# A change to a kernel

A Trainium2 kernel in Tile. Each change is traced through the code before it is run; then its result is given, and at the end why.

## The inputs

The reference program's inputs, by name, type and shape:

~~~text
L0_attn_x: float32 [2, 2048, 256]
L0_attn_lambdas: float32 [6, 1, 1, 256]
L0_attn_k_A: float32 [256, 64]
L0_attn_k_B: float32 [64, 256]
L0_attn_g_A: float32 [256, 128]
L0_attn_g_B: float32 [128, 256]
L0_attn_w_A: float32 [256, 64]
L0_attn_w_B: float32 [64, 256]
L0_attn_w_miu: float32 [1, 1, 256]
L0_attn_a_A: float32 [256, 64]
L0_attn_a_B: float32 [64, 256]
L0_attn_a_time: float32 [1, 1, 256]
L0_attn_x_A: float32 [256, 192]
L0_attn_x_B: float32 [6, 32, 256]
L0_attn_x_miu: float32 [1, 1, 256]
L0_attn_x_time: float32 [4, 64]
L0_attn_gn_gamma: float32 [256]
L0_attn_gn_beta: float32 [256]
L0_attn_rW: float32 [256, 256]
L0_attn_kW: float32 [256, 256]
L0_attn_vW: float32 [256, 256]
L0_attn_oW: float32 [256, 256]
L0_ffn_wi: float32 [1024, 256]
L0_ffn_bi: float32 [1024]
L0_ffn_wo: float32 [256, 1024]
L0_ffn_bo: float32 [256]
L0_ffn_lora_A: float32 [8, 16, 256]
L0_ffn_lora_B: float32 [8, 1024, 16]
L0_ffn_gate_w: float32 [8, 256]
L0_ffn_gate_b: float32 [8]
~~~

## The kernel

This version passes the check below.

~~~python
import math
from contextlib import ExitStack
import concourse.bass as bass
import concourse.tile as tile
from concourse import mybir
from concourse.masks import make_identity
from concourse._compat import with_exitstack
F32 = mybir.dt.float32
U8 = mybir.dt.uint8
AF = mybir.ActivationFunctionType
ALU = mybir.AluOpType
AX = mybir.AxisListType
P = 128
B, T, C = 2, 2048, 256
H, HS = 4, 64
DFF, E, R = 1024, 8, 16
L = 64
SUP = 256
NK = SUP // (B * L)
NCH = SUP // L
LEVELS = [1, 2, 4, 8, 16, 32]
LMAX = LEVELS[-1]
LN_EPS = 1e-5
GN_EPS = 1e-5 * H
DW = 66
LOG_TINY = -87.3365
CV = {"lam": 0, "x_miu": 6, "w_miu": 7, "a_time": 8, "x_time": 9}
@with_exitstack
def timemix_gated_by_lora_experts(ctx: ExitStack, tc: tile.TileContext, a: dict, out: bass.AP):
    nc = tc.nc
    PS = bass.MemoryType.PSUM
    const = ctx.enter_context(tc.tile_pool(name="const", bufs=1))
    wp = ctx.enter_context(tc.tile_pool(name="weights", bufs=1))
    hold = ctx.enter_context(tc.tile_pool(name="hold", bufs=1))
    sb2 = ctx.enter_context(tc.tile_pool(name="sb2", bufs=2))
    sb1 = ctx.enter_context(tc.tile_pool(name="sb1", bufs=1))
    ps_f = ctx.enter_context(tc.tile_pool(name="ps_f", bufs=4, space=PS))
    ps_inv = ctx.enter_context(tc.tile_pool(name="ps_inv", bufs=1, space=PS))
    ps_ch = ctx.enter_context(tc.tile_pool(name="ps_ch", bufs=1, space=PS))
    def psf(name):
        return ps_f.tile([P, 512], F32, tag="f", name=name)
    def t512(tag, name, bufs=None):
        return sb2.tile([P, 2, SUP], F32, tag=tag, name=name, bufs=bufs)
    ctx.enter_context(tc.manual_schedule(engines={mybir.EngineType.PE}))
    columns = [0]
    def matmul(out, lhsT, rhs, **kw):
        n = math.prod(rhs.shape[1:])
        side_by_side = (2 if lhsT.shape[0] <= 64 else 1) * (2 if lhsT.shape[1] <= 64 else 1)
        columns[0] += max(n, lhsT.shape[1]) // side_by_side
        nc.tensor.matmul(out, lhsT, rhs, **kw)
    def transpose(out, in_):
        columns[0] += P // 2
        nc.tensor.transpose(out, in_, ident)
    xin = a["x"].rearrange("(b n k p) c -> b n p k c", b=B, k=NK, p=L)
    xout = out.rearrange("b (n k p) c -> b n p k c", k=NK, p=L)
    NBLK = B * T // SUP
    xs_t = {}
    def half(b):
        return slice(L * b, L * b + L)
    def load_x(i):
        if i < NBLK and i not in xs_t:
            t = sb2.tile([P, NK, C], F32, tag="x", name=f"x{i}", bufs=4)
            for b in range(B):
                nc.sync.dma_start(out=t[half(b)], in_=xin[b, i])
            xs_t[i] = t
    load_x(0)
    cvec = const.tile([P, 2, 10], F32, name="cvec")
    nc.sync.dma_start(out=cvec, in_=a["cvec"].rearrange("(m p) j -> p m j", p=P))
    gateb = const.tile([P, E], F32, name="gateb")
    nc.sync.dma_start(out=gateb, in_=a["gate_b"].partition_broadcast(P))
    def weight(name, rows=P):
        src = a[name]
        k, n = src.shape[0] // rows, src.shape[1]
        t = wp.tile([rows, k, n], F32, name=f"w_{name}")
        nc.sync.dma_start(out=t, in_=src.rearrange("(k p) n -> p k n", p=rows))
        return t
    xA = weight("x_A")
    xB = weight("x_B", 96)
    lgT = weight("lgT")
    wkA = weight("wkA")
    wkB = weight("wkB")
    rWT = weight("rWT")
    kWT = weight("kWT")
    wiT = weight("wiT")
    lBT = weight("lBT")
    load_x(1)
    aA = weight("a_A")
    aB = wp.tile([P, C], F32, name="w_a_B")
    for b in range(2):
        nc.sync.dma_start(out=aB[half(b)], in_=a["a_B"])
    gA = weight("g_A")
    vWT = weight("vWT")
    gB = weight("g_B")
    woT = weight("woT")
    oWT = weight("oWT")
    biT = const.tile([P, DFF // P], F32, name="biT")
    nc.sync.dma_start(out=biT, in_=a["bi"].rearrange("(k p) -> p k", p=P), allow_slow_non_contiguous=True)
    gamma = const.tile([P, C], F32, name="gamma")
    nc.sync.dma_start(out=gamma, in_=a["gn_gamma"].partition_broadcast(P))
    beta = const.tile([P, C], F32, name="beta")
    nc.sync.dma_start(out=beta, in_=a["gn_beta"].partition_broadcast(P))
    bo2 = const.tile([P, C], F32, name="bo2")
    nc.sync.dma_start(out=bo2, in_=a["bo"].partition_broadcast(P))
    nc.vector.tensor_scalar(bo2, bo2, 2.0, None, ALU.mult)
    ident = const.tile([P, P], F32, name="ident")
    make_identity(nc, ident)
    eye = const.tile([P, L], F32, name="eye")
    for b in range(B):
        nc.vector.tensor_copy(eye[half(b)], ident[half(b), half(b)])
    ones = const.tile([P, P], F32, name="ones")
    nc.gpsimd.memset(ones, 1.0)
    lower = const.tile([P, E, E], F32, name="lower")
    nc.gpsimd.memset(lower, 1.0)
    nc.gpsimd.affine_select(out=lower, in_=lower, compare_op=ALU.is_gt, fill=0.0, base=0,
                            pattern=[[1, E], [-1, E]], channel_multiplier=0)
    mask = const.tile([P, len(LEVELS), LMAX], U8, name="mask")
    maskT = const.tile([P, len(LEVELS), LMAX], U8, name="maskT")
    def constants():
        yield "F"
        for t in STbuf:
            nc.gpsimd.memset(t, 0.0)
        for t in Dbuf + M1buf:
            nc.vector.memset(t, 0.0)
            yield "F"
        for m, second in ((mask, 0), (maskT, 1)):
            mf = hold.tile([P, len(LEVELS) * LMAX], F32, name=f"mf{second}")
            nc.gpsimd.memset(mf, 1.0)
            for li, h in enumerate(LEVELS):
                n, lo = LMAX // h, second * h
                for b in range(B):
                    mv = mf[half(b), li * LMAX : (li + 1) * LMAX].rearrange("p (n h) -> p n h", h=h)
                    nc.gpsimd.affine_select(out=mv, in_=mv, compare_op=ALU.is_ge, fill=0.0, base=-lo,
                                            pattern=[[-2 * h, n], [0, h]], channel_multiplier=1)
                    nc.gpsimd.affine_select(out=mv, in_=mv, compare_op=ALU.is_ge, fill=0.0, base=lo + h - 1,
                                            pattern=[[2 * h, n], [0, h]], channel_multiplier=-1)
                if li % 2:
                    yield "F"
            nc.vector.tensor_copy(m, mf.rearrange("p (l c) -> p l c", c=LMAX))
        yield None
    def mask_of(m, li, h, k):
        n = LMAX // h
        v = m[:, li, :].rearrange("p (n h) -> p n h", h=h)
        return v.unsqueeze(1).broadcast_to([P, k, n, h])
    def runs(ap, h, which):
        d = len(ap.shape)
        if d == 2:
            return ap.rearrange("p (n w h) -> p n w h", w=2, h=h)[:, :, which, :]
        return ap.rearrange("p m (n w h) -> p m n w h", w=2, h=h)[:, :, :, which, :]
    xtsel = const.tile([P, 2, H], F32, name="xtsel")
    nc.gpsimd.memset(xtsel, 0.0)
    for c in range(2):
        for par in range(2):
            rows = slice(64 * par, 64 * par + 64)
            nc.vector.tensor_copy(xtsel[rows, c, 2 * c + par : 2 * c + par + 1],
                                  cvec[rows, c, CV["x_time"] : CV["x_time"] + 1])
    def cv(name, c, j=0):
        k = CV[name] + j
        return cvec[:, c, k : k + 1]
    Dbuf = [hold.tile([P, 2, 8 * NK, DW], F32, name=f"D{j}") for j in range(2)]
    M1buf = [hold.tile([P, NK * H, L], F32, name=f"M1_{j}") for j in range(2)]
    STbuf = [hold.tile([P, 2, B, L], F32, name=f"ST_{j}") for j in range(2)]
    first = hold.tile([P, 2, NCH, L], F32, name="first")
    nc.gpsimd.memset(first, 0.0)
    xT_last = [first]
    data = {}
    state = [0]
    count = {"M1": 0}
    def take(bufs, kind):
        count[kind] += 1
        return bufs[count[kind] % len(bufs)]
    def normed(i):
        q = data[i] = {}
        load_x(i + 1)
        xt = q["x"] = xs_t.pop(i)
        st = sb1.tile([P, NK, 6], F32, tag="bst", name=f"bst{i}")
        mv = sb1.tile([P, NK, 2], F32, tag="bmv", name=f"bmv{i}")
        for k in range(NK):
            nc.vector.bn_stats(st[:, k, :], xt[:, k, :])
            nc.vector.bn_aggr(mv[:, k, :], st[:, k, :])
        rstd = sb1.tile([P, NK], F32, tag="rstd", name=f"rstd{i}")
        nc.vector.tensor_scalar(rstd, mv[:, :, 1], LN_EPS, None, ALU.add)
        nc.scalar.activation(rstd, rstd, AF.Sqrt)
        nc.vector.reciprocal(rstd, rstd)
        xn = q["xn"] = sb1.tile([P, 2, SUP], F32, tag="xn", name=f"xn{i}")
        for k in range(NK):
            nc.vector.tensor_scalar(xn[:, k, :], xt[:, k, :], mv[:, k, 0:1], rstd[:, k : k + 1],
                                    ALU.subtract, ALU.mult)
    def turned(i):
        q = data[i]
        xTp = psf(f"xTp{i}").rearrange("p (c t) -> p c t", c=2)
        for c in range(2):
            for k in range(NK):
                transpose(xTp[:, c, k * P : (k + 1) * P], q["xn"][:, k, c * P : (c + 1) * P])
        xT = q["xT"] = sb2.tile([P, 2, SUP], F32, tag="xT", name=f"xT{i}", bufs=3)
        nc.scalar.copy(xT, xTp)
        dx = q["dx"] = sb1.tile([P, 2, SUP], F32, tag="dx", name=f"dx{i}")
        xj = xT.rearrange("p c (j t) -> p c j t", t=L)
        dj = dx.rearrange("p c (j t) -> p c j t", t=L)
        xm_, dm = xT.rearrange("p c (j t) -> p (c j) t", t=L), dx.rearrange("p c (j t) -> p (c j) t", t=L)
        nc.gpsimd.tensor_sub(dm[:, :, 1:], xm_[:, :, 0 : L - 1], xm_[:, :, 1:])
        nc.gpsimd.tensor_sub(dj[:, :, B:, 0:1], xj[:, :, 0 : NCH - B, L - 1 : L], xj[:, :, B:, 0:1])
        before = xT_last[0]
        nc.gpsimd.tensor_sub(dj[:, :, 0:B, 0:1], before[:, :, NCH - B :, L - 1 : L], xj[:, :, 0:B, 0:1])
        xT_last[0] = xj
        xm = q["xm"] = sb1.tile([P, 2, SUP], F32, tag="xm", name=f"xm{i}")
        for c in range(2):
            nc.vector.scalar_tensor_tensor(xm[:, c, :], dx[:, c, :], cv("x_miu", c), xT[:, c, :],
                                           ALU.mult, ALU.add)
    def front(i):
        yield "F"
        if i == 0:
            normed(0)
            turned(0)
        q = data[i]
        xT, xm, dx = q["xT"], q["xm"], q["dx"]
        lgp = psf(f"lgp{i}")[:, : NK * (P + E)].rearrange("p (k r) -> p k r", k=NK)
        for k in range(NK):
            for c in range(2):
                matmul(lgp[:, k, :], xT[:, c, k * P : (k + 1) * P], lgT[:, c, :], start=(c == 0), stop=(c == 1))
        lg = sb1.tile([P, NK, E], F32, tag="lg", name=f"lg{i}")
        nc.vector.tensor_tensor(lg, lgp[:, :, P:], gateb.unsqueeze(1).broadcast_to([P, NK, E]), ALU.add)
        low = q["low"] = sb2.tile([P, NK, P], F32, tag="low", name=f"low{i}")
        nc.scalar.copy(low, lgp[:, :, 0:P])
        yield "F"
        mixp = psf(f"mixp{i}").rearrange("p (m t) -> p m t", m=2)
        for m in range(2):
            for c in range(2):
                matmul(mixp[:96, m, :], xA[:, c, m * 96 : (m + 1) * 96], xm[:, c, :],
                       start=(c == 0), stop=(c == 1))
        mix = sb1.tile([96, 2, SUP], F32, tag="mix", name=f"mix{i}")
        nc.scalar.activation(mix, mixp[:96], AF.Tanh)
        mx = sb1.tile([P, NK], F32, tag="mx", name=f"mx{i}")
        nc.vector.tensor_reduce(mx, lg, AX.X, ALU.max)
        for k in range(NK):
            nc.vector.tensor_scalar(lg[:, k, :], lg[:, k, :], mx[:, k : k + 1], LOG_TINY,
                                    ALU.subtract, ALU.max)
        ex = sb1.tile([P, NK, E], F32, tag="ex", name=f"ex{i}")
        nc.scalar.activation(ex, lg, AF.Exp)
        gt = sb1.tile([P, NK, E, E], F32, tag="gt", name=f"gt{i}")
        ge = sb1.tile([P, NK, E, E], F32, tag="ge", name=f"ge{i}")
        other = lg.unsqueeze(2).broadcast_to([P, NK, E, E])
        own = lg.unsqueeze(3).broadcast_to([P, NK, E, E])
        nc.vector.tensor_tensor(gt, other, own, ALU.is_gt)
        nc.vector.tensor_tensor(ge, other, own, ALU.is_ge)
        nc.vector.tensor_tensor(ge, ge, lower.unsqueeze(1).broadcast_to([P, NK, E, E]), ALU.mult)
        nc.vector.tensor_tensor(gt, gt, ge, ALU.max)
        rank = sb1.tile([P, NK, E], F32, tag="rank", name=f"rank{i}")
        nc.vector.tensor_reduce(rank, gt, AX.X, ALU.add)
        oh = q["oh"] = sb2.tile([P, NK, 2, E], F32, tag="oh", name=f"oh{i}")
        for s in range(2):
            nc.vector.tensor_scalar(oh[:, :, s, :], rank, float(s), None, ALU.is_equal)
        den = sb1.tile([P, NK], F32, tag="den", name=f"den{i}")
        nc.vector.tensor_reduce(den, ex, AX.X, ALU.add)
        nc.vector.reciprocal(den, den)
        nc.vector.scalar_tensor_tensor(ex, rank, 2.0, ex, ALU.is_lt, ALU.mult)
        vsum = q["vsum"] = sb2.tile([P, NK], F32, tag="vsum", name=f"vsum{i}")
        nc.vector.tensor_reduce(vsum, ex, AX.X, ALU.add)
        nc.vector.tensor_tensor(vsum, vsum, den, ALU.mult)
        def mixed(*groups):
            mp = [psf(f"miu{i}_{g}").rearrange("p (c t) -> p c t", c=2) for g in groups]
            for c in range(2):
                for g, p in zip(groups, mp):
                    r0, m = 32 * (g % 3), g // 3
                    matmul(p[:, c, :], xB[r0 : r0 + 32, m, c * P : (c + 1) * P], mix[r0 : r0 + 32, m, :],
                           start=True, stop=True)
            xds = []
            for g, p in zip(groups, mp):
                xd = t512("ta", f"xd{i}_{g}", 6)
                for c in range(2):
                    nc.vector.scalar_tensor_tensor(xd[:, c, :], p[:, c, :], cv("lam", c, g), dx[:, c, :],
                                                   ALU.add, ALU.mult)
                nc.gpsimd.tensor_add(xd, xd, xT)
                xds.append(xd)
            return xds
        def project(w, src, name):
            p = psf(name).rearrange("p (c t) -> p c t", c=2)
            for co in range(2):
                for c in range(2):
                    matmul(p[:, co, :], w[:, c, co * P : (co + 1) * P], src[:, c, :],
                           start=(c == 0), stop=(c == 1))
            return p
        AR = q["AR"] = sb2.tile([P, 2, 516], F32, tag="AR", name=f"AR{i}", bufs=3)
        BK = q["BK"] = sb2.tile([P, 2, 2 * SUP], F32, tag="BK", name=f"BK{i}", bufs=3)
        rv = AR[:, 1, 1:513].rearrange("p (c t) -> p c t", c=2)
        av = AR[:, 0, 0:512].rearrange("p (c t) -> p c t", c=2)
        bv = BK[:, 0, :].rearrange("p (c t) -> p c t", c=2)
        kv = BK[:, 1, :].rearrange("p (c t) -> p c t", c=2)
        yield "M"
        xw, xk = mixed(1, 2)
        yield "M"
        xr, xa = mixed(0, 4)
        yield "F"
        wkp = psf(f"wkp{i}")[:, :SUP]
        for c in range(2):
            for j, src in ((0, xw), (1, xk)):
                matmul(wkp[half(j), :], wkA[:, c, half(j)], src[:, c, :], start=(c == 0), stop=(c == 1))
        wk = sb1.tile([P, SUP], F32, tag="wk", name=f"wk{i}")
        nc.scalar.activation(wk, wkp, AF.Tanh)
        aap = psf(f"aap{i}")[:, :P]
        for c in range(2):
            for j in range(2):
                matmul(aap[half(j), :], aA[:, c, :], xa[:, c, j * P : (j + 1) * P], start=(c == 0), stop=(c == 1))
        aa = sb1.tile([P, P], F32, tag="aa", name=f"aa{i}")
        nc.scalar.copy(aa, aap)
        yield "F"
        nc.scalar.copy(rv, project(rWT, xr, f"rp{i}"))
        yield "F"
        kp = ps_ch.tile([P, 2, 512], F32, tag="ch", name=f"kp{i}")
        for co in range(2):
            for c in range(2):
                matmul(kp[:, co, 0:SUP], kWT[:, c, co * P : (co + 1) * P], xk[:, c, :], start=(c == 0), stop=False)
        zp = psf(f"zp{i}").rearrange("p (c t) -> p c t", c=2)
        for co in range(2):
            for dst, j in ((zp[:, co, :], 0), (kp[:, co, 0:SUP], 1)):
                matmul(dst, wkB[half(j), 0, co * P : (co + 1) * P], wk[half(j), :], start=(j == 0), stop=True)
        agp = [psf(f"agp{i}")[:, 0 : 2 * P].rearrange("p (c t) -> p c t", c=2), kp[:, :, SUP : SUP + P]]
        for co in range(2):
            for j in range(2):
                matmul(agp[j][:, co, :], aB[half(j), co * P : (co + 1) * P], aa[half(j), :], start=True, stop=True)
        kp = kp[:, :, 0:SUP]
        kraw = sb1.tile([P, 2, SUP], F32, tag="kraw", name=f"kraw{i}")
        nc.scalar.copy(kraw, kp)
        ksq = sb1.tile([P, 2, SUP], F32, tag="ksq", name=f"ksq{i}")
        nc.scalar.activation(ksq, kp, AF.Square)
        dec = q["dec"] = sb2.tile([P, 2 * SUP], F32, tag="dec", name=f"dec{i}")
        dec3 = dec.rearrange("p (c t) -> p c t", c=2)
        for co in range(2):
            nc.scalar.activation(dec3[:, co, :], zp[:, co, :], AF.Sigmoid, bias=cv("w_miu", co))
        ag = sb1.tile([P, 2, SUP], F32, tag="ag", name=f"ag{i}")
        for co in range(2):
            for j in range(2):
                nc.scalar.activation(ag[:, co, j * P : (j + 1) * P], agp[j][:, co, :], AF.Sigmoid,
                                     bias=cv("a_time", co))
        nc.gpsimd.tensor_add(ksq[:, 0, :], ksq[:, 0, :], ksq[:, 1, :])
        nc.vector.tensor_scalar(dec, dec, 2.0**-114, math.exp(-0.5), ALU.max, ALU.mult)
        yield "M"
        xg, xv = mixed(5, 3)
        yield "F"
        ssp = psf(f"ssp{i}")[:, :SUP]
        matmul(ssp, ones, ksq[:, 0, :], start=True, stop=True)
        rn = sb1.tile([P, SUP], F32, tag="rn", name=f"rn{i}")
        nc.vector.tensor_scalar(rn, ssp, 1e-24, None, ALU.max)
        nc.vector.reciprocal(rn, rn)
        yield "F"
        ggp = psf(f"ggp{i}")[:, :SUP]
        for c in range(2):
            matmul(ggp, gA[:, c, :], xg[:, c, :], start=(c == 0), stop=(c == 1))
        gg = q["gg"] = sb2.tile([P, SUP], F32, tag="gg", name=f"gg{i}", bufs=3)
        nc.scalar.activation(gg, ggp, AF.Tanh)
        nc.scalar.activation(rn, rn, AF.Sqrt)
        sq = t512("ta", f"sq{i}", 6)
        nc.scalar.activation(sq, dec3, AF.Sqrt)
        kn = t512("ta", f"kn{i}", 6)
        nc.gpsimd.tensor_mul(kn, kraw, rn.unsqueeze(1).broadcast_to([P, 2, SUP]))
        nc.scalar.mul(av, kn, -1.0)
        nc.vector.scalar_tensor_tensor(bv, ag, 2.0, kn, ALU.mult, ALU.mult)
        nc.gpsimd.tensor_mul(kv, kn, sq)
        yield "F"
        vp = psf(f"vp{i}").rearrange("p (k c) -> p k c", k=NK)
        for k in range(NK):
            for c in range(2):
                matmul(vp[:, k, :], xv[:, c, k * P : (k + 1) * P], vWT[:, c, :],
                       start=(c == 0), stop=(c == 1))
        V = q["V"] = sb2.tile([P, NK, C], F32, tag="V", name=f"V{i}", bufs=3)
        nc.scalar.copy(V, vp)
        rk = t512("ta", f"rk{i}", 6)
        nc.gpsimd.tensor_mul(rk, kn, rv)
        if i + 1 < NBLK:
            normed(i + 1)
            yield "F"
            turned(i + 1)
        yield "F"
        bop = psf(f"bop{i}")[:, : NK * H].rearrange("p (k h) -> p k h", h=H)
        for k in range(NK):
            for c in range(2):
                matmul(bop[:, k, :], rk[:, c, k * P : (k + 1) * P], xtsel[:, c, :],
                       start=(c == 0), stop=(c == 1))
        bon = q["bon"] = sb2.tile([P, NK * H], F32, tag="bon", name=f"bon{i}", bufs=3)
        nc.vector.tensor_copy(bon, bop.rearrange("p k h -> p (k h)"))
        yield None
    def levels(i):
        q = data[i]
        AR, BK = q["AR"], q["BK"]
        D = q["D"] = Dbuf[i % 2]
        X = sb1.tile([P, NK * H, L], F32, tag="X", name=f"X{i}")
        Z = q["Z"] = sb2.tile([P, NK * H, L], F32, tag="Z", name=f"Z{i}")
        def blocks():
            for k in range(NK):
                for pair in range(2):
                    for b in range(B):
                        for par in range(2):
                            yield k, pair, b, par, half(par), ((pair * NK + k) * B + b) * L
        def products(li, h):
            levp = [psf(f"lev{i}_{h}_{par}").rearrange("p (m q n h) -> p m q n h", m=4 * NK, q=2, h=h)
                    for par in range(2)]
            for key in range(2):
                for k, pair, b, par, rows, c0 in blocks():
                    matmul(levp[par][half(b), (k * 2 + pair) * 2 + key], BK[rows, key, c0 : c0 + L],
                           runs(AR[rows, :, c0 : c0 + L], h, 1), start=True, stop=True)
            for par in range(2):
                nc.vector.copy_predicated(
                    runs(D[:, par, :, 0:L], h, 1), mask_of(mask, li, h, 8 * NK),
                    levp[par].rearrange("p m q n h -> p (m q) n h"))
        def last_queries():
            lp = [psf(f"last{i}_{par}")[:, 0 : 4 * NK].unsqueeze(2) for par in range(2)]
            for key in range(2):
                for k, pair, b, par, rows, c0 in blocks():
                    matmul(lp[par][half(b), (k * 2 + pair) * 2 + key, :], BK[rows, key, c0 : c0 + L],
                           AR[rows, 1, c0 + L : c0 + L + 1], start=True, stop=True)
            for par in range(2):
                nc.vector.tensor_copy(
                    D[:, par].rearrange("p (m q) v -> p m q v", q=2)[:, :, 1, L : L + 1], lp[par])
        def decay_on(h):
            np_ = SUP // h
            bpv = q["bp"].rearrange("p (n w) -> p n w", w=2)
            first = bpv[:, :, 0:1].unsqueeze(1).broadcast_to([P, 2, np_, h])
            second = bpv[:, :, 1:2].unsqueeze(1).broadcast_to([P, 2, np_, h])
            ka = runs(BK, h, 0)
            nc.gpsimd.tensor_mul(ka, ka, second)
            qa = runs(AR[:, :, 0 : 2 * SUP], h, 1)
            nc.vector.tensor_tensor(qa, qa, first, ALU.mult)
            nbp = sb2.tile([P, np_], F32, tag=f"bp{2 * h}", name=f"bp{i}_{2 * h}", bufs=3 if h == LMAX else 1)
            nc.gpsimd.tensor_mul(nbp, bpv[:, :, 0], bpv[:, :, 1])
            q["bp"] = nbp
        def each():
            for e in range(H):
                for k in range(NK):
                    for b in range(B):
                        yield e, k, b, k * H + e
        def inv_tile(name):
            t = ps_inv.tile([P, NK, 512], F32, tag="inv", name=name).rearrange("p k (e v) -> p (k e) v", e=H)
            return t[:, :, 0:LMAX], t[:, :, LMAX : LMAX + L]
        def by_run(t, h):
            return t.rearrange("p m (n h) -> p m n h", h=h)
        def first_inverse():
            nt = ps_inv.tile([P, 2, 512], F32, tag="inv", name=f"n{i}")[:, :, 0 : NK * 2 * LMAX]
            nt = nt.rearrange("p z (m n) -> p z m n", n=LMAX)
            for k, pair, b, par, rows, c0 in blocks():
                matmul(nt[half(b), par, k * 2 + pair, :], AR[rows, 0, c0 : c0 + L],
                       runs(BK[rows, 0, c0 : c0 + L], 1, 0).squeeze(2), start=True, stop=True)
            for par in range(2):
                xv = X.rearrange("p (m z) (n w) -> p z m n w", z=2, w=2)[:, par, :, :, 0]
                nc.vector.copy_predicated(xv, maskT[:, 0, :].unsqueeze(1).broadcast_to([P, NK * 2, LMAX]),
                                          nt[:, par])
        def transposed(zt):
            for e, k, b, m in each():
                matmul(zt[half(b ^ k), m], X[half(b), m, :], eye[half(b)], start=True, stop=True)
        def inverse1(li, h, m1):
            m1 = by_run(m1, h)
            for e, k, b, m in each():
                matmul(m1[half(b ^ k), m], D[half(b), e % 2, (k * 2 + e // 2) * 4, 0:L],
                       runs(X[half(b), m, :], h, 0), start=True, stop=True)
        def inverse2(li, h, xp):
            xp, M1 = by_run(xp, h), q["M1"]
            for e, k, b, m in each():
                matmul(xp[half(b), m], Z[half(b ^ k), m, :], runs(M1[half(b ^ k), m, :], h, 0),
                       start=True, stop=True)
            nc.vector.copy_predicated(runs(X, h, 0), mask_of(maskT, li, h, NK * H), xp)
        def last_inverse(li, h, zp):
            zp, M1 = by_run(zp, h), q["M1"]
            for e, k, b, m in each():
                matmul(zp[half(b), m], M1[half(b), m, :], runs(Z[half(b), m, :], h, 1),
                       start=True, stop=True)
            nc.vector.copy_predicated(runs(Z, h, 1), mask_of(mask, li, h, NK * H), zp)
        q["bp"] = q["dec"]
        nc.gpsimd.tensor_copy(X, eye.unsqueeze(1).broadcast_to([P, NK * H, L]))
        yield "T"
        products(0, 1)
        first_inverse()
        decay_on(1)
        yield "T"
        products(1, 2)
        decay_on(2)
        zt = inv_tile(f"zt{i}_1")[1]
        transposed(zt)
        nc.scalar.copy(Z, zt)
        for li, h in list(enumerate(LEVELS))[1:]:
            yield "T"
            m1, zt = inv_tile(f"m1p{i}_{h}")
            inverse1(li, h, m1)
            if h > 2:
                transposed(zt)
            M1 = q["M1"] = take(M1buf, "M1")
            nc.scalar.copy(runs(M1, h, 0), by_run(m1, h))
            if h > 2:
                nc.scalar.copy(Z, zt)
            yield "T"
            if h < LMAX:
                products(li + 1, 2 * h)
                decay_on(2 * h)
                inverse2(li, h, inv_tile(f"x{i}_{h}")[0])
            else:
                last_queries()
                lastr = AR[:, 1, 1:513].rearrange("p (m t) -> p m t", t=L)[:, :, L - 1 : L]
                nc.vector.tensor_tensor(lastr, lastr, q["bp"].unsqueeze(2), ALU.mult)
                last_inverse(li, h, inv_tile(f"z{i}_{h}")[0])
        yield None
    def chunks(i):
        q = data[i]
        AR, BK, V, xt = q["AR"], q["BK"], q["V"], q["x"]
        D, Z = q["D"], q["Z"]
        bpk = q["bp"].rearrange("p (a k b) -> p a k b", a=2, k=NK)
        Y = sb1.tile([P, NK, C], F32, tag="Y", name=f"Y{i}")
        YS = t512("tc", f"YS{i}")
        BT = [None] * NK
        def of_head(ap, e):
            return ap[:, e * L : (e + 1) * L]
        def pair_matrix(k, b, par, pair, key, query):
            return D[half(b), par, ((k * 2 + pair) * 2 + key) * 2 + query, query : query + L]
        def ch_tile(name):
            return ps_ch.tile([P, 2, 512], F32, tag="ch", name=name)
        def by_pair(ap):
            return ap.rearrange("p z (a j) -> p z a j", a=2)
        def like(ap):
            return ap.rearrange("p (a z j) -> p z a j", a=2, z=2)
        def keys_by_token(k):
            BTp = psf(f"BTp{i}_{k}").rearrange("p (a y s) -> p a y s", a=2, y=2)
            for pair in range(2):
                c0 = (pair * NK + k) * B * L
                for key in range(2):
                    transpose(BTp[:, pair, key, :], BK[:, key, c0 : c0 + P])
            BT[k] = sb2.tile([P, 2, 2, P], F32, tag="BT", name=f"BT{i}_{k}")
            nc.scalar.copy(BT[k], BTp)
        yield "T"
        rvp = ch_tile(f"rvp{i}")[:, :, 0:C]
        for k in range(NK):
            for e in range(H):
                for b in range(B):
                    matmul(of_head(rvp[half(b ^ k), k], e), pair_matrix(k, b, e % 2, e // 2, 1, 0),
                           of_head(V[half(b), k, :], e), start=True, stop=True)
        RV = sb1.tile([P, NK, C], F32, tag="RV", name=f"RV{i}")
        nc.scalar.copy(RV, rvp)
        for k in range(NK):
            S = STbuf[state[0] % 2]
            Sn = STbuf[(state[0] + 1) % 2]
            state[0] += 1
            yield "T"
            sa = ch_tile(f"sa{i}_{k}")
            for query, flip in ((0, k), (1, 0)):
                dst = by_pair(sa[:, :, query * P : (query + 1) * P])
                for pair in range(2):
                    for b in range(B):
                        for par in range(2):
                            c0 = ((pair * NK + k) * B + b) * L + query
                            matmul(dst[half(b ^ flip), par, pair, :], AR[half(par), query, c0 : c0 + L],
                                   S[half(par), pair, b, :], start=True, stop=True)
            rhs = sb1.tile([P, C], F32, tag="rhs", name=f"rhs{i}_{k}")
            nc.vector.tensor_tensor(like(rhs), by_pair(sa[:, :, 0:P]), like(RV[:, k, :]), ALU.add)
            nc.scalar.copy(like(YS[:, k, :]), by_pair(sa[:, :, P : 2 * P]))
            yield "N"
            keys_by_token(k)
            yield "T"
            up = ch_tile(f"up{i}_{k}")[:, 0, 0:C]
            for e in range(H):
                for b in range(B):
                    matmul(of_head(up[half(b)], e), Z[half(b ^ k), k * H + e, :], of_head(rhs[half(b ^ k)], e),
                           start=True, stop=True)
            U = sb1.tile([P, C], F32, tag="U", name=f"U{i}_{k}")
            nc.scalar.copy(U, up)
            Sd = sb1.tile([P, 2, B, L], F32, tag="Sd", name=f"Sd{i}_{k}")
            nc.gpsimd.tensor_mul(Sd, S, bpk[:, :, k, :].unsqueeze(3).broadcast_to([P, 2, B, L]))
            yield "T"
            uv = ch_tile(f"uv{i}_{k}")
            sp = by_pair(uv[:, :, 0:P])
            for pair in range(2):
                for key, val in ((1, V[:, k, :]), (0, U)):
                    for par in range(2):
                        for b in range(B):
                            matmul(sp[half(par), b, pair, :], BT[k][half(b), pair, key, half(par)],
                                   of_head(val[half(b)], 2 * pair + par), start=(key == 1), stop=(key == 0))
            yp = uv[:, :, P : P + C]
            for e in range(H):
                for key, val in ((1, V[:, k, :]), (0, U)):
                    for b in range(B):
                        matmul(of_head(yp[half(b), b], e), pair_matrix(k, b, e % 2, e // 2, key, 1),
                               of_head(val[half(b)], e), start=(key == 1), stop=(key == 0))
            nc.vector.tensor_tensor(Sn.rearrange("p a b j -> p b a j"), sp, Sd.rearrange("p a b j -> p b a j"), ALU.add)
            for b in range(B):
                nc.scalar.copy(Y[half(b), k, :], yp[half(b), b])
        yield 6
        KH = NK * H
        def heads(t):
            return t.rearrange("p k (h j) -> p (k h) j", j=HS)
        def per_head(t):
            return t.unsqueeze(2).broadcast_to([P, KH, HS])
        nc.gpsimd.tensor_add(Y, Y, YS)
        gmean = sb1.tile([P, KH], F32, tag="gmean", name=f"gmean{i}")
        nc.vector.tensor_reduce(gmean, heads(Y), AX.X, ALU.add)
        nc.vector.tensor_scalar(gmean, gmean, 1.0 / HS, None, ALU.mult)
        nc.vector.tensor_tensor(heads(Y), heads(Y), per_head(gmean), ALU.subtract)
        ysq = t512("tc", f"ysq{i}")
        nc.scalar.activation(ysq, Y, AF.Square)
        yield 7
        gvar = sb1.tile([P, KH], F32, tag="gvar", name=f"gvar{i}")
        nc.vector.tensor_reduce(gvar, heads(ysq), AX.X, ALU.add)
        nc.vector.tensor_scalar(gvar, gvar, 1.0 / HS, GN_EPS, ALU.mult, ALU.add)
        nc.scalar.activation(gvar, gvar, AF.Sqrt)
        nc.vector.reciprocal(gvar, gvar)
        nc.vector.tensor_tensor(heads(Y), heads(Y), per_head(gvar), ALU.mult)
        nc.gpsimd.tensor_mul(Y, Y, gamma.unsqueeze(1).broadcast_to([P, NK, C]))
        nc.gpsimd.tensor_add(Y, Y, beta.unsqueeze(1).broadcast_to([P, NK, C]))
        bonv = t512("tc", f"bonv{i}")
        nc.gpsimd.tensor_mul(heads(bonv), heads(V), per_head(q["bon"]))
        nc.gpsimd.tensor_add(Y, Y, bonv)
        yield 8
        gp = psf(f"gp{i}").rearrange("p (k c) -> p k c", k=NK)
        for k in range(NK):
            matmul(gp[:, k, :], q["gg"][:, k * P : (k + 1) * P], gB[:, 0, :], start=True, stop=True)
        nc.vector.tensor_tensor(Y, Y, gp, ALU.mult)
        yield 9
        ygp = psf(f"ygp{i}").rearrange("p (c t) -> p c t", c=2)
        for c in range(2):
            for k in range(NK):
                transpose(ygp[:, c, k * P : (k + 1) * P], Y[:, k, c * P : (c + 1) * P])
        yg = t512("tc", f"yg{i}")
        nc.scalar.copy(yg, ygp)
        yield 10
        finish_experts(i)
        op = psf(f"op{i}").rearrange("p (k c) -> p k c", k=NK)
        for k in range(NK):
            for c in range(2):
                matmul(op[:, k, :], yg[:, c, k * P : (k + 1) * P], oWT[:, c, :],
                       start=(c == 0), stop=(c == 1))
        gate = q["gate"]
        nc.vector.tensor_tensor(gate, op, gate, ALU.mult)
        nc.gpsimd.tensor_add(xt, xt, gate)
        for b in range(B):
            nc.sync.dma_start(out=xout[b, i], in_=xt[half(b)])
        del data[i]
        yield None
    def experts(i):
        yield "F"
        q = data[i]
        xT, oh, vsum = q["xT"], q["oh"], q["vsum"]
        la = t512("tf", f"la{i}").rearrange("p k (s r) -> p k s r", s=2)
        for s in range(2):
            (nc.vector, nc.gpsimd)[s].tensor_tensor(
                la[:, :, s, :].rearrange("p k (e r) -> p k e r", r=R),
                q["low"].rearrange("p k (e r) -> p k e r", r=R),
                oh[:, :, s, :].unsqueeze(3).broadcast_to([P, NK, E, R]), ALU.mult)
        yield "F"
        latp = psf(f"latp{i}").rearrange("p (s t) -> p s t", s=2)
        for s in range(2):
            for k in range(NK):
                transpose(latp[:, s, k * P : (k + 1) * P], la[:, k, s, :])
        lat = t512("tf", f"lat{i}")
        nc.scalar.copy(lat, latp)
        yield "F"
        hT = sb1.tile([P, DFF // P, SUP], F32, tag="hT", name=f"hT{i}")
        for f in range(DFF // P):
            fc = slice(f * P, (f + 1) * P)
            basep = psf(f"basep{i}_{f}")[:, :SUP]
            for c in range(2):
                matmul(basep, wiT[:, c, fc], xT[:, c, :], start=(c == 0), stop=(c == 1))
            base = sb2.tile([P, SUP], F32, tag="base", name=f"base{i}_{f}")
            nc.scalar.activation(base, basep, AF.Identity, bias=biT[:, f : f + 1])
            yield "F"
            lop = psf(f"lop{i}_{f}").rearrange("p (s t) -> p s t", s=2)
            matmul(lop, lBT[:, 0, fc], lat, start=True, stop=True)
            hs = sb2.tile([P, 2, SUP], F32, tag="hs", name=f"hs{i}_{f}")
            nc.vector.tensor_tensor(hs, lop, base.unsqueeze(1).broadcast_to([P, 2, SUP]), ALU.add)
            nc.scalar.activation(hs, hs, AF.Relu)
            nc.gpsimd.tensor_add(hT[:, f, :], hs[:, 0, :], hs[:, 1, :])
            yield "F"
        gate = q["gate"] = t512("gate", f"gate{i}", 3)
        for k in range(NK):
            fop = psf(f"fop{i}_{k}")[:, :C]
            for f in range(DFF // P):
                matmul(fop, hT[:, f, k * P : (k + 1) * P], woT[:, f, :],
                       start=(f == 0), stop=(f == DFF // P - 1))
            nc.vector.tensor_tensor(gate[:, k, :], fop, bo2, ALU.add)
            yield "F"
        sg = t512("tf", f"sg{i}")
        for k in range(NK):
            nc.scalar.activation(sg[:, k, :], gate[:, k, :], AF.Sigmoid, scale=vsum[:, k : k + 1])
            nc.vector.scalar_tensor_tensor(gate[:, k, :], gate[:, k, :], vsum[:, k : k + 1], sg[:, k, :],
                                           ALU.mult, ALU.mult)
        yield None
    class Part:
        def __init__(self, gen, total):
            self.gen, self.total, self.done = gen, total, 0
            self.kind = next(gen)
        def step(self):
            before = columns[0]
            self.kind = next(self.gen)
            self.done += columns[0] - before
        def live(self):
            return self.kind is not None
        def progress(self):
            return self.done / self.total
    FRONT, EXPERTS, OTHER, TURNS = 8992, 12544, 2304, 12
    ex = [0, None]
    def experts_at():
        return ex[0] + (min(ex[1].progress(), 0.999) if ex[1] else 0.0)
    def experts_step():
        if ex[1] is None:
            ex[1] = Part(experts(ex[0]), EXPERTS)
        ex[1].step()
        if not ex[1].live():
            ex[:] = ex[0] + 1, None
    def experts_ready():
        return ex[0] < NBLK and "vsum" in data.get(ex[0], {})
    def finish_experts(i):
        while ex[0] <= i:
            experts_step()
    def experts_due(w, frac):
        if w < 0:
            return 0.8 * max(0.0, (frac - 0.3) / 0.7)
        return min(NBLK, 0.8 + 0.92 * (w + frac) if w < NBLK else 0.8 + 0.92 * NBLK + frac)
    for w in range(-1, NBLK + 1):
        lv = Part(levels(w), 1) if 0 <= w < NBLK else None
        ch = Part(chunks(w - 1), OTHER) if 0 <= w - 1 else None
        fr = Part(front(w + 1), FRONT) if w + 1 < NBLK else None
        co = Part(constants(), 1) if w < 0 else None
        start = experts_due(w, 0.0)
        share = max(experts_due(w, 1.0) - start, 1e-6)
        total = (FRONT if fr else 0) + share * EXPERTS + (OTHER if ch else 0)
        spent = 0
        for j in range(TURNS):
            for p in (lv, ch):
                if p and p.kind == "T":
                    p.step()
            before = columns[0]
            if fr and fr.kind == "M":
                fr.step()
            while ch and (ch.kind == "N" or isinstance(ch.kind, int) and ch.kind <= j):
                ch.step()
            if co and co.live():
                co.step()
            end, frac = total * (j + 1) / TURNS, (j + 1) / TURNS
            while spent + columns[0] - before < end or j == TURNS - 1:
                ahead = []
                if fr and (fr.kind == "F" or fr.kind == "M" and j == TURNS - 1):
                    ahead.append((fr.progress(), 0, fr.step))
                if experts_ready() and (experts_at() < experts_due(w, frac) - 1e-3 or ahead and j < TURNS - 1):
                    ahead.append(((experts_at() - start) / share, 1, experts_step))
                if not ahead:
                    break
                min(ahead, key=lambda a: a[:2])[2]()
            spent += columns[0] - before
        while ch and ch.live():
            ch.step()
        while co and co.live():
            co.step()
        assert not any(p and p.live() for p in (lv, ch, fr, co))
def kernel(**inputs):
    import numpy as np
    import concourse.bacc as bacc
    from concourse.bass_utils import run_bass_kernel_spmd
    g = {k[3:]: np.asarray(v) for k, v in inputs.items()}
    at = {k[5:]: v for k, v in g.items() if k.startswith("attn_")}
    ff = {k[4:]: v for k, v in g.items() if k.startswith("ffn_")}
    flat = {
        "x": at["x"].reshape(B * T, C),
        "cvec": np.stack([*at["lambdas"].reshape(6, C), at["x_miu"].reshape(C), at["w_miu"].reshape(C),
                          at["a_time"].reshape(C), at["x_time"].reshape(C)], axis=1),
        "x_A": at["x_A"],
        "x_B": at["x_B"].reshape(192, C),
        "rWT": at["rW"].T, "kWT": at["kW"].T, "vWT": at["vW"].T, "oWT": at["oW"].T,
        "wkA": np.concatenate([at["w_A"], at["k_A"]], axis=1),
        "wkB": np.concatenate([at["w_B"], at["k_B"]], axis=0),
        "a_A": at["a_A"], "a_B": at["a_B"], "g_A": at["g_A"], "g_B": at["g_B"],
        "gn_gamma": at["gn_gamma"], "gn_beta": at["gn_beta"],
        "lgT": np.concatenate([ff["lora_A"].reshape(E * R, C), ff["gate_w"]], axis=0).T, "gate_b": ff["gate_b"],
        "lBT": ff["lora_B"].transpose(0, 2, 1).reshape(E * R, DFF),
        "wiT": ff["wi"].T, "bi": ff["bi"], "woT": ff["wo"].T, "bo": ff["bo"],
    }
    nc = bacc.Bacc("TRN2", target_bir_lowering=False, num_devices=1)
    arrays, args = {}, {}
    for name, v in flat.items():
        v = np.ascontiguousarray(v)
        arrays[f"in_{name}"] = v
        args[name] = nc.dram_tensor(f"in_{name}", v.shape, mybir.dt.from_np(v.dtype), kind="ExternalInput").ap()
    out = nc.dram_tensor("out_0", (B, T, C), F32, kind="ExternalOutput").ap()
    with tile.TileContext(nc) as tc:
        timemix_gated_by_lora_experts(tc, args, out)
    r = run_bass_kernel_spmd(nc, [arrays], core_ids=[0])
    return r.results[0]["out_0"]
~~~

## The check

Each version is built for the chip and then run in the instruction-level simulator with its race detector on. The run must end, and the outputs must be finite and agree with the reference within bounds. A version can fail by a data race, a semaphore race, a deadlock, NaN or inf, wrong values, a read of memory that it has not written, or a refusal by the build. The simulator fills memory that was never written with NaN and refuses most reads of bytes that still belong to an earlier tile. Tile gives a tile its slot at its first write; tiles of one tag take their slots in the order in which the code first writes them, while other ready work may be reordered; a deadlock over slots is found when the kernel is built.

## Change 1, to the kernel above

~~~diff
--- before.py
+++ after.py
@@ -41,7 +41,7 @@
         return ps_f.tile([P, 512], F32, tag="f", name=name)
     def t512(tag, name, bufs=None):
         return sb2.tile([P, 2, SUP], F32, tag=tag, name=name, bufs=bufs)
-    ctx.enter_context(tc.manual_schedule(engines={mybir.EngineType.PE}))
+    ctx.enter_context(tc.manual_schedule(engines={mybir.EngineType.PE, mybir.EngineType.DVE}))
     columns = [0]
     def matmul(out, lhsT, rhs, **kw):
         n = math.prod(rhs.shape[1:])
@@ -59,7 +59,7 @@
         return slice(L * b, L * b + L)
     def load_x(i):
         if i < NBLK and i not in xs_t:
-            t = sb2.tile([P, NK, C], F32, tag="x", name=f"x{i}", bufs=4)
+            t = sb2.tile([P, NK, C], F32, tag="x", name=f"x{i}", bufs=5)
             for b in range(B):
                 nc.sync.dma_start(out=t[half(b)], in_=xin[b, i])
             xs_t[i] = t
@@ -253,7 +253,7 @@
         nc.vector.tensor_reduce(den, ex, AX.X, ALU.add)
         nc.vector.reciprocal(den, den)
         nc.vector.scalar_tensor_tensor(ex, rank, 2.0, ex, ALU.is_lt, ALU.mult)
-        vsum = q["vsum"] = sb2.tile([P, NK], F32, tag="vsum", name=f"vsum{i}")
+        vsum = q["vsum"] = sb2.tile([P, NK], F32, tag="vsum", name=f"vsum{i}", bufs=3)
         nc.vector.tensor_reduce(vsum, ex, AX.X, ALU.add)
         nc.vector.tensor_tensor(vsum, vsum, den, ALU.mult)
         def mixed(*groups):
~~~

### Trace

1. The hunks.
- `manual_schedule(engines={PE, DVE})`: VectorE now issues in code order as TensorE already did. It touches every tag that VectorE writes or reads.
- Tag `x` goes from 4 to 5 slots, one tile being 2·256·4 = 2048 bytes per partition.
- Tag `vsum` goes from 2 to 3 slots, one tile being 8 bytes.

2. What hunk 1 can break. Fixed order removes no dependence, so the question is a cycle: a VectorE write waiting for a slot whose last reader stands later in the code. If every tile finds its predecessor's last access earlier in the code, code order is itself a legal run.

3. Which tiles cross generators? Window `w` runs `levels(w)`, `chunks(w-1)` and `front(w+1)`, with NBLK = 16. Experts follow `0.8 + 0.92 * (w + frac)`: 0.8 at the start of w=0, 7.24 at w=7, 13.68 at w=14. The last turn of each window runs experts up to due. Near the end experts therefore fall more than a window behind the front.

4. `vsum`. `front(14)` writes it early in w=13, where experts stand at 12.76, so `experts(12)` has not issued `scale=vsum[...]`. Two slots would put the first write of vsum14 before the last read of vsum12: a VectorE cycle. With three, vsum14 takes vsum11's slot, finished at 12.0. In general `front(w+1)` needs `experts(w-2)` finished, i.e. position w-1; 0.8+0.92w exceeds that by 1.8-0.08w, 0.68 at w=14. No cycle.

5. `oh` and `low` keep two slots. Is oh14 written before oh12 is read? Both readers are the `la` multiplies, in the first step of `experts(12)`, before any column is counted. At 12.76 that step is past. At w=14, oh15 needs `la` of block 13, and experts stand at 13.68. The first trip (oh0, oh1) has free slots. Closed.

6. `gate`, three slots, first written by VectorE through `gate[:, k, :], fop, bo2`. Experts cannot pass block w+1, because `experts_ready` asks for its `vsum`. gate(w+1) takes gate(w-2), last read in `chunks(w-2)`, which ended in window w-1. Closed.

7. `xT`, three slots: xT15 is written late in w=13 in `turned(15)`. xT12's last TensorE reads, `wiT ... xT`, come about two thirds through experts 12, already passed near 12.76 or soon after, long before that point. `x`: in window w `normed(w+2)` loads x(w+3), with x(w-1) live until the end of chunks; five tiles, five slots.

8. Tag `ta`, six slots, nine tiles per front: xw, xk, xr, xa, xg, xv, sq, kn, rk. Before sq is first written xw is used (last read by `wkp`), before kn also xk (by `kp`), before rk also xr (by `rWT`). Block 1: before its xw, xk, xr and xa are written, xa, xg, xv and sq of block 0 are all used, and before its xg and xv so are kn and rk, read by `kv`, `rk` and `bop`. Closed.

9. PSUM. Could a `psf` tile stay unread across a yield while four more are written? `products` holds two and reads both through `copy_predicated` in the same step; `mixed` two; `front` reads `zp` and `agp` in their step; `lop`, `fop`, `bop`, `gp` and `op` likewise. The one-slot `ch` and `inv` tiles are also consumed before the next yield. No later VectorE read is waited for.

10. Single-slot VectorE tiles. `xn` of i+1 follows the transposes of xn(i). `xm` of i+1 comes in `turned(i+1)`, after `mixp`. `rhs` for k=1 follows `up` of k=0. `Y` is finished at `ygp`. AR, BK, V and bon span windows i-1 to i+1, and three slots put the next writer in window i+2. D alternates by `i % 2`: D(i+2) starts after `chunks(i)` ends.

11. The opening: VectorE waits for `bo` before `eye` and `xtsel`, only a delay, since nothing feeding `bo2` needs VectorE. `constants()` clears D in w=-1, ahead of `products(0, 1)`.

12. Same-engine hazards: the Trainium skill says a VectorE read right after a write needs a semaphore; Tile still tracks dependencies under a fixed order. No operand changes, so quadrant starts stand.

13. Space in bytes: const about 5168, weights 38976, hold 26624, sb2 99832 after the change, sb1 35672; about 206272. The Trainium skill gives about 208 KiB usable, 212992. Some 6.5 KiB remain, enough for small padding.

14. Weighing: no cycle was found. The riskiest new write is vsum14 under in-order VectorE, closed by `bufs=3`; next is oh14, closed by the early `la`. A pass is forecast, the residual risk being a deadlock over a slot.

Verdict before the run: it passes the check (chance of passing: 88 in 100).

### Result

The version passed the check.

## Why change 1 passed

A near version deadlocked:

~~~text
DeadlockException: Deadlock detected!
Tile X12_13406 (needed by I-13408, InstTensorCopy from kernel.py::466) is waiting for a slot of tag 'X' of pool 'sb1' (bufs=1); all of that tag's slots are held by X11_12308.
Tile x14_13304 (needed by I-13305, InstDMACopy from kernel.py::64) is waiting for a slot of tag 'x' of pool 'sb2' (bufs=4); all of that tag's slots are held by x10_8893, x11_9976, x12_11173, x13_12206.
Tile vsum12_12428 (needed by I-12429, InstTensorReduce from kernel.py::257) is waiting for a slot of tag 'vsum' of pool 'sb2' (bufs=2); all of that tag's slots are held by vsum10_10264, vsum11_11351.
[cut]
~~~

From that version to this one:

~~~diff
--- before.py
+++ after.py
@@ -60,5 +60,5 @@
     def load_x(i):
         if i < NBLK and i not in xs_t:
-            t = sb2.tile([P, NK, C], F32, tag="x", name=f"x{i}", bufs=4)
+            t = sb2.tile([P, NK, C], F32, tag="x", name=f"x{i}", bufs=5)
             for b in range(B):
                 nc.sync.dma_start(out=t[half(b)], in_=xin[b, i])
@@ -254,5 +254,5 @@
         nc.vector.reciprocal(den, den)
         nc.vector.scalar_tensor_tensor(ex, rank, 2.0, ex, ALU.is_lt, ALU.mult)
-        vsum = q["vsum"] = sb2.tile([P, NK], F32, tag="vsum", name=f"vsum{i}")
+        vsum = q["vsum"] = sb2.tile([P, NK], F32, tag="vsum", name=f"vsum{i}", bufs=3)
         nc.vector.tensor_reduce(vsum, ex, AX.X, ALU.add)
         nc.vector.tensor_tensor(vsum, vsum, den, ALU.mult)
~~~

The risky line is `engines={mybir.EngineType.PE, mybir.EngineType.DVE}`: VectorE must now follow code order, so a write may not wait for a slot whose last reader comes later on that queue. By the slot rule stated in the check, that is a cycle.

`vsum` is the tight tag. `front(w+1)` writes it in its second step; the last reader is the VectorE multiply in the tail of `experts`. Experts are due at `0.8 + 0.92 * (w + frac)`. With two slots, vsum(w+1) needs `experts(w-1)` finished, position w. At w=10 that is 10.0, just enough; at w=11 it is 10.92. The near version stopped on exactly that: "vsum12_12428" waits, slots held by vsum10 and vsum11. `bufs=3` lowers the need to position w-1, leaving 0.68 at w=14.

The x14 and X12 lines are likely consequences. x14 is loaded in w=11 but first read by VectorE in `normed(14)`, in w=12, after the code of `chunks(10)` ends, so four slots alone show no VectorE cycle. Four for `x` with three for `vsum` was not run. In the kernel before the change VectorE was free to run the expert tail before the vsum write.

On a chip. No chip run of this version is shown, and a pass in the simulator leaves that open.

The trace in hindsight. The forecast was right. Step 4 decided it: with two slots it predicts the cycle, with three it closes it. Its example, vsum14 at 12.76, would fail too, but the first case is one the step did not seek: vsum12 in w=11, where 10.92 is below 11. Recounting the 206272 bytes, the `ta` tiles and the margins in steps 3 to 8 gives the same numbers. The result settles the build's slot order and the space fit, including the padding that step 13 left open. It does not settle whether the fifth `x` slot was needed; step 7 only shows that five suffice.

To carry over. When an engine is put under code order, find for each tag it writes the first block at which the write precedes the last read of the tile whose slot it takes, especially where one generator is paced slower (0.92 per window) than the other.
